# A change to a kernel

A Trainium2 kernel in raw Bass. Each change is traced through the code before it is run; then its result is given, and at the end why.

## The inputs

From the reference program:

~~~python
kernel_name = 'mk_vit_tower_d4_tok_img1024_r4_b042b9'
~~~

The reference program's inputs, by name, type and shape:

~~~text
x: float32 [16, 3, 112, 112]
L0_tok_W1: float32 [768, 256]
L0_tok_b1: float32 [256]
L0_tok_W2: float32 [256, 256]
L0_tok_b2: float32 [256]
L0_attn_Wq: float32 [512, 256]
L0_attn_Wkv_down: float32 [64, 256]
L0_attn_Wk_up: float32 [512, 64]
L0_attn_Wv_up: float32 [512, 64]
L0_attn_Wo: float32 [256, 512]
L0_ffn_Wg: float32 [256, 8]
L0_ffn_Ws1: float32 [256, 512]
L0_ffn_Ws3: float32 [256, 512]
L0_ffn_Ws2: float32 [512, 256]
L0_ffn_We1: float32 [8, 256, 512]
L0_ffn_We3: float32 [8, 256, 512]
L0_ffn_We2: float32 [8, 512, 256]
L1_attn_W1_q: float32 [64, 256]
L1_attn_W2_q: float32 [64, 256]
L1_attn_W1_k: float32 [64, 256]
L1_attn_W2_k: float32 [64, 256]
L1_attn_W_v: float32 [256, 256]
L1_attn_b_v: float32 [256]
L1_attn_W_out: float32 [256, 256]
L1_attn_b_out: float32 [256]
L1_ffn_w1: float32 [1024, 256]
L1_ffn_b1: float32 [1024]
L1_ffn_w2: float32 [256, 1024]
L1_ffn_b2: float32 [256]
L2_attn_Wq: float32 [256, 256]
L2_attn_bq: float32 [256]
L2_attn_Wk: float32 [256, 256]
L2_attn_bk: float32 [256]
L2_attn_Wv: float32 [256, 256]
L2_attn_bv: float32 [256]
L2_attn_Wo: float32 [256, 256]
L2_attn_bo: float32 [256]
L2_attn_conv_w: float32 [16, 16, 3]
L2_attn_conv_b: float32 [16]
L2_ffn_q_proj_w: float32 [128, 256]
L2_ffn_router_w: float32 [48, 128]
L2_ffn_aux_keys: float32 [1024, 128]
L2_ffn_aux_values: float32 [1024, 256]
L2_ffn_reliability_mask: float32 [1024]
L2_ffn_unc_w1: float32 [64, 256]
L2_ffn_unc_b1: float32 [64]
L2_ffn_unc_w2: float32 [1, 64]
L2_ffn_unc_b2: float32 [1]
L2_ffn_gate_w1: float32 []
L2_ffn_gate_bias: float32 []
L3_attn_Wq: float32 [256, 256]
L3_attn_Wk: float32 [256, 256]
L3_attn_Wv: float32 [256, 256]
L3_attn_Wo: float32 [256, 256]
L3_ffn_W_r: float32 [256, 256]
L3_ffn_W_k: float32 [256, 256]
L3_ffn_W_v: float32 [256, 256]
L3_ffn_mu_r: float32 [256]
L3_ffn_mu_k: float32 [256]
~~~

## The kernel

This version passes the check below. Parts that the changes do not touch are left out, as marked.

~~~python
from contextlib import ExitStack
from itertools import zip_longest
import numpy as np
import concourse.bass as bass
from concourse import mybir
ALU = mybir.AluOpType
ACT = mybir.ActivationFunctionType
AX = mybir.AxisListType
F32 = mybir.dt.float32
F16 = mybir.dt.float16
F8 = mybir.dt.float8e4
BF = mybir.dt.bfloat16
U32 = mybir.dt.uint32
P = 128
IMAGES = 16
# ... lines 16 to 18 left out
TILES = IMAGES // PAIR
LANES = 2
STEPS = TILES // LANES
VALID = PAIR * TOK
D = 256
DC = D // P
PATCH = 768
PC = PATCH // P
HEADS = 16
HD = D // HEADS
HPC = P // HD
# ... lines 30 to 37 left out
FF = 512
FFC = FF // P
EXPERTS = 8
BRANCHES = EXPERTS + 1
HALF = IMAGES * TOK // 2
UNITS = FFC * 2
EXPERT_WORDS = 2 * DC * FF + FFC * D
GRAIN = P
SIDES = P // GRAIN
SLOT_TILES = (2 * IMAGES * TOK + EXPERTS * (GRAIN - 1)) // GRAIN * GRAIN // P
GRAINS = SLOT_TILES * SIDES
# ... lines 49 to 54 stand in the diff
QC = QFF // P
KWIN = 8
KOUT = 6
BLOCKS = 9
KPAD = KOUT * BLOCKS + 2
# ... lines 60 to 70 left out
def tile_of(i, lane):
    return i * LANES + lane
def spread(ap, axis, n):
    out = ap.unsqueeze(axis)
    shape = list(out.shape)
    shape[axis] = n
    return out.broadcast_to(shape)
# ... lines 78 to 87 left out
class Chain:
    def __init__(self, eng, own):
        self.eng, self.own = eng, own
    def add(self, ins):
        self.own.n += 1
        ins.then_inc(self.own.sem, 1)
        return self.own.n
    def wait(self, n):
        self.eng.wait_ge(self.own.sem, n)
    def link(self, ins):
        self.wait(self.add(ins))
def lanes(i):
    return range(LANES) if i is not None else ()
# ... lines 101 to 103 left out
def rounds(eng, steps, before):
    through(zip_longest(before, steps(0, None)))
    for i in range(STEPS - 1):
        through(steps(i + 1, i))
    return steps(None, STEPS - 1)
def build(nc, a, out):
    with ExitStack() as ctx:
        def sb(name, shape, dt=F32):
            return ctx.enter_context(nc.sbuf_tensor(name, shape, dt))
        def sem(name):
            return ctx.enter_context(nc.semaphore(name))
        ps = ctx.enter_context(nc.psum_tensor("ps", [P, 8, 512], F32))
        def bank(lane, k):
            return ps[:, 4 * lane + k, :]
        def banks(lane, k, n):
            return ps[:, 4 * lane + k:4 * lane + k + n, :]
        class Carver:
            def __init__(self, base, size, dt=F32):
                self.base, self.size, self.dt, self.at = base, size, dt, 0
            def take(self, shape, dt=F32):
                n = int(np.prod(shape[1:]))
                words = n * mybir.dt.size(dt) // 4
                assert self.at + words <= self.size, (self.at, words, self.size)
                v = self.base[0:shape[0], self.at:self.at + words]
                self.at += words
                if dt != self.dt:
                    v = v.bitcast(dt)
                if len(shape) > 2:
                    names = [f"d{k}" for k in range(len(shape) - 1)]
                    v = v.rearrange(f"p ({' '.join(names)}) -> p {' '.join(names)}",
                                    **{k: s for k, s in zip(names, shape[1:])})
                return v
        experts = sb("experts", [P, EXPERTS * EXPERT_WORDS])
        common = sb("common", [P, EXPERT_WORDS])
        early_words = Carver(experts, EXPERTS * EXPERT_WORDS)
        early_words.at = (EXPERTS - 2) * EXPERT_WORDS
        common_words = Carver(common, EXPERT_WORDS)
        late = Carver(experts, EXPERTS * EXPERT_WORDS)
        homes = {"tokens": early_words, "tokens_out": early_words, "big": early_words, "lines": common_words,
                 "quant": late, "conv": late, "memory": late, "rope": late, "mix": late}
        LATE = ("quant", "conv", "memory", "rope", "mix")
        loads = {}
        def load(group, name, view=None, shape=None, dt=F32):
            src = a[name] if view is None else view
            shape = shape or list(src.shape)
            t = homes[group].take(shape, dt) if group in homes else sb("w_" + name, shape, dt)
            loads.setdefault(group, []).append((t, src))
            return t
# ... lines 152 to 159 left out
        ident = load("gate", "ident")
# ... lines 161 to 165 left out
        wg = load("gate", "gate", chunked("gate"))
        ramp = load("gate", "ramp")
        off_grid = load("gate", "off_grid")
        below = load("gate", "below")
        spill = load("gate", "spill")
        grains = load("gate", "grains")
        earlier_rows = load("gate", "earlier_rows")
        wl = load("lines", "line_w", chunked("line_w"))
        wv1 = load("lines", "line_v", chunked("line_v"))
# ... lines 175 to 183 stand in the diff
        qb2 = load("quant", "q_b2", rows("q_b2"))
        cwq = load("conv", "conv_wq", chunked("conv_wq"))
        cbq = load("conv", "conv_bq")
        cwk = load("conv", "conv_wk", chunked("conv_wk"))
        cbk = load("conv", "conv_bk")
# ... lines 189 to 192 left out
        taps = late.take([P, HEADS, 3])
# ... lines 194 to 202 left out
        rkT = late.take([RDP + 1, SLOTS])
# ... lines 204 to 221 left out
        h = sb("h", [P, TILES, D])
        stat = sb("stat", [P, LANES, nc.vector.BN_STATS_DIM])
        meanvar = sb("meanvar", [P, LANES, 2])
        rstd = sb("rstd", [P, LANES, 2])
        half_power = sb("half_power", [P, 1])
        eps = sb("eps", [P, 1])
        one = sb("one", [P, 1])
        spare = sb("spare", [P, LANES])
        credit = sb("credit", [P, 1])
        spare_late = sb("spare_late", [P, LANES])
        spare_act = sb("spare_act", [P, LANES])
        xn = sb("xn", [P, LANES, D])
        xT = sb("xT", [P, LANES, DC, P])
        vbd = sb("vbd", [P, LANES, PAIR, HPAIRS, 2, VW])
        smax = sb("smax", [P, LANES, HEADS])
        rden = sb("rden", [P, LANES, HEADS])
        on = sb("on", [P, LANES, BIG_D])
        oT = sb("oT", [P, LANES, BIG_C, P])
        y = sb("y", [P, LANES, D])
        padded_words = 3300
        padded = sb("padded", [P, padded_words])
        arena_words = 13600
        arena = sb("arena", [P, arena_words])
        x_slots = nc.dram_tensor("x_slots", [SPILL + 2 * TILES * (P - VALID), D], F32)
        y_slots = nc.dram_tensor("y_slots", [SPILL, D], F32)
        cut = Carver(padded, padded_words)
# ... lines 248 to 273 left out
        room_sems = {"room": sem("room")}
        ROOMS = ("big", "lines", "quant", "conv", "memory", "rope", "mix")
        early, late_part = Own(sem("dve_early")), Own(sem("dve_late"))
        own_pool = Own(sem("pool_own"))
        def all_read(dve, room, steps=STEPS):
            dve.wait_ge(room["room"], room.base + LANES * steps + LANES)
        def norm_stats(dve, s, chain, i, src=h, into=None):
            into = meanvar if into is None else into
            for l in range(LANES):
                n = chain.add(nc.vector.bn_stats(stat[:, l], src[:, tile_of(i, l)] if src is h else src[:, l]))
            chain.wait(n)
            nc.vector.memset(spare[:], 0.0)
            for l in range(LANES):
                nc.vector.bn_aggr(into[:, l], stat[:, l]).then_inc(s["stats"], 1)
        def norm_power(pool, s, i, lane):
            pool.wait_ge(s["stats"], s.done(i, lane))
            nc.gpsimd.tensor_tensor(rstd[:, lane, 0:1], meanvar[:, lane, 1:2], eps[:, 0:1],
                                    ALU.add).then_inc(s["veps"], 1)
            pool.wait_ge(s["veps"], s.done(i, lane))
            nc.gpsimd.tensor_tensor(rstd[:, lane, 1:2], rstd[:, lane, 0:1], half_power[:, 0:1],
                                    ALU.pow).then_inc(s["rstd"], 1)
        def norm_apply(dve, s, i, lane, into=None):
            dve.wait_ge(s["rstd"], s.done(i, lane))
            nc.vector.tensor_scalar(xn[:, lane] if into is None else into[:, tile_of(i, lane)], h[:, tile_of(i, lane)], meanvar[:, lane, 0:1],
                                    rstd[:, lane, 1:2], ALU.subtract, ALU.mult).then_inc(s["xn"], 1)
        def norm_start(dve, s, chain, nxt, into=None):
            if nxt == 0:
                norm_stats(dve, s, chain, nxt)
                for l in range(LANES):
                    norm_apply(dve, s, nxt, l, into)
            if nxt is not None and nxt + 1 < STEPS:
                norm_stats(dve, s, chain, nxt + 1)
        def norm_finish(dve, s, nxt, into=None):
# ... lines 307 to 311 left out
        def norm_powers(pool, s, i):
            for n in ((0, 1) if i == 0 else (i + 1,)):
                if n < STEPS:
                    for l in range(LANES):
                        norm_power(pool, s, n, l)
# ... lines 317 to 390 left out
        def project_out(pe, s, w, i, lane):
# ... lines 392 to 395 left out
            mm.then_inc(s["y_psum"], 1)
        def residual(dve, s, room, chain, bias, i, lane):
            dve.wait_ge(s["y_psum"], s.done(i, lane))
            n = tile_of(i, lane)
            src = bank(lane, 2)[:, 0:D]
            if bias is not None:
                chain.link(nc.vector.tensor_tensor(y[:, lane], src, bias[:], ALU.add))
                src = y[:, lane]
            nc.vector.tensor_tensor(h[:, n], h[:, n], src, ALU.add).then_inc(room["room"], 1)
        def load_group(sp, g):
            for t, src in loads[g]:
                sp.dma_start(t[:], src).then_inc(loaded[g], 16)
# ... lines 408 to 410 left out
        def load_expert(sp, into, x, signal):
            n = 2 * DC * FF
            sp.dma_start(into[:, 0:n], a["moe_up"][x].rearrange("p s c f -> p (s c f)")).then_inc(signal, 16)
            sp.dma_start(into[:, n:EXPERT_WORDS], a["moe_down"][x].rearrange("p f d -> p (f d)")).then_inc(signal, 16)
        def tokens_stage():
# ... lines 416 to 418 left out
            u_psum, hid_ready, y_psum = sem("tok_u"), sem("tok_hid"), sem("tok_y")
            y_room = sem("tok_y_room")
            def sync(sp):
                load_group(sp, "tokens")
                sp.dma_start(patches[:, 0:LANES], a["patches"][:, 0:LANES]).then_inc(first_in, 16)
                load_group(sp, "tokens_out")
                sp.dma_start(patches[:, LANES:TILES], a["patches"][:, LANES:TILES]).then_inc(patches_in, 16)
                for g in ("gate", "big"):
                    load_group(sp, g)
                sp.wait_ge(zeroed, 5)
# ... lines 429 to 433 left out
            def tensor(pe, before):
                need(pe, "tokens")
                def step(i):
# ... lines 437 to 447 left out
                    for l in range(LANES):
# ... lines 449 to 453 left out
                        mm.then_inc(y_psum, 1)
# ... lines 455 to 470 left out
            def vector(dve, before):
                need(dve, "tokens_out")
                with dve.Fori(0, STEPS) as i:
                    for l in range(LANES):
                        dve.wait_ge(y_psum, done(i, l))
# ... lines 476 to 480 left out
                nc.gpsimd.memset(credit[:], 0.0).then_inc(room_sems["room"], LANES)
            return dict(sync=sync, tensor=tensor, scalar=scalar, vector=vector, gpsimd=gpsimd)
        def big_stage():
# ... lines 484 to 498 left out
            def tensor(pe, before):
# ... lines 500 to 516 left out
                def steps(nxt, cur):
# ... lines 518 to 583 left out
                    for l in lanes(cur):
# ... lines 585 to 588 left out
                        mm.then_inc(e["y_psum"], 1)
# ... lines 590 to 630 left out
            def vector(dve, before):
# ... lines 632 to 637 left out
                ones.wait(early.n)
                first, second = Chain(dve, early), Chain(dve, late_part)
                def steps(nxt, cur):
                    if nxt is None:
                        all_read(dve, room, steps=STEPS - 1)
                    norm_start(dve, s, first, nxt)
                    yield
                    for l in lanes(cur):
# ... lines 646 to 648 left out
                        second.link(nc.vector.tensor_reduce(mx, sc, AX.X, ALU.max))
                        nc.vector.tensor_tensor(probs[:, l, :, 0:TOK].rearrange("p (m g) k -> p g m k", g=2), sc,
                                                spread(mx, 3, TOK), ALU.subtract).then_inc(e["shifted"], 1)
# ... lines 652 to 657 left out
                    for l in lanes(cur):
# ... lines 659 to 662 left out
                        second.link(nc.vector.reciprocal(rd, o[:, :, :, RANK]))
                        nc.vector.tensor_tensor(on[:, l].rearrange("p (m g d) -> p g m d", g=2, m=4),
                                                o[:, :, :, 0:RANK], spread(rd, 3, RANK), ALU.mult
# ... lines 666 to 673 left out
                    for l in lanes(cur):
                        dve.wait_ge(e["y_psum"], done(cur, l))
                        nc.vector.tensor_tensor(h[:, tile_of(cur, l)], h[:, tile_of(cur, l)],
                                                bank(l, 3)[:, 0:D], ALU.add).then_inc(room["room"], 1)
                    if nxt is None:
                        all_read(dve, room)
                return rounds(dve, steps, before)
            def gpsimd(pool):
# ... lines 682 to 687 stand in the diff
            xT_all = cut.take([P, TILES, DC, P])
            gated = cut.take([P, 2, HALF])
            gates = cut.take([P, TILES, EXPERTS])
            top = cut.take([P, TILES, 8])
            index = cut.take([P, TILES, 8], U32)
            place = cut.take([P, 2, TILES])
            chosen = cut.take([P, 2, TILES, EXPERTS])
            both = cut.take([P, TILES + 1, EXPERTS], BF)
            earlier16 = cut.take([P, P], BF)
            ones16 = cut.take([P, P], BF)
            left = cut.take([P, EXPERTS])
            filled = cut.take([P, EXPERTS, MOST])
            sizes = cut.take([P, EXPERTS])
            before_it = cut.take([P, EXPERTS, EXPERTS])
            begin = cut.take([P, EXPERTS])
            end = cut.take([P, EXPERTS])
            base = cut.take([P, TILES, EXPERTS])
# ... lines 705 to 723 stand in the diff
            s = Shared(norm_sems, NORMS.index("experts"))
            e = {k: sem("moe_" + k) for k in (
                "logit_psum", "gates", "tables", "both", "rank", "slots", "owner",
# ... lines 727 to 732 stand in the diff
                with eng.Fori(0, STEPS - 1) as i:
                    through(front(i + 1, i))
            def in_half(ap, half):
                n = TILES // 2
                v = ap[:, half * n:(half + 1) * n].rearrange("p t (b s) -> p t b s", b=PAIR)
                return v[:, :, :, 0:TOK]
            def sync(sp):
                sp.wait_ge(room_sems["room"], TILES + LANES)
                for x in range(EXPERTS - 2, EXPERTS):
                    load_expert(sp, expert(x), x, expert_in)
                def fetch(i):
                    if i >= AHEAD:
                        sp.wait_ge(e["xg_psum"], i - AHEAD + 1)
                    sp.dma_start(xg[:, i % AHEAD], x_slots[i * P:(i + 1) * P]).then_inc(xg_in[i % AHEAD], 16)
# ... lines 747 to 758 stand in the diff
            def tensor(pe, before):
                need(pe, "gate")
                def front(i, last):
                    yield
                    for l in range(LANES):
# ... lines 764 to 766 left out
                    for l in range(LANES):
                        pe.wait_ge(s["xT"], s.done(i, l))
                        if last is not None:
                            pe.wait_ge(e["gates"], done(last, l))
                        for c in range(DC):
                            mm = pe.matmul(bank(l, 1)[:, 0:EXPERTS], xT_all[:, tile_of(i, l), c], wg[:, c],
                                           start=(c == 0), stop=(c == DC - 1))
                        mm.then_inc(e["logit_psum"], 1)
                through(zip_longest(before, front(0, None)))
                for i in range(1, STEPS):
# ... lines 777 to 782 stand in the diff
                        pe.wait_ge(e["made"], unit - 1)
                    for side in range(2):
                        for c in range(DC):
                            at = (side * DC + c) * FF + f * P
# ... lines 787 to 808 stand in the diff
                owners = {}
                def half_of(g):
# ... lines 811 to 819 stand in the diff
                    mm.then_inc(e["xg_psum"], 1)
                def up(i):
                    for g in range(SIDES):
# ... lines 823 to 832 stand in the diff
                            for g in range(SIDES):
                                mm = pe.matmul(ps[half_of(g), 4 + 2 * (i % 2) + side, 0:FF], xgT[:, i % 2, c, half_of(g)],
                                               by_expert[:, owners[i * SIDES + g], at:at + FF],
                                               start=(c == 0), stop=(c == DC - 1))
# ... lines 837 to 851 stand in the diff
                            mm = pe.matmul(ps[half_of(g), 1, 0:D], madeT[:, i % 2, f, half_of(g)],
                                           by_expert[:, owners[i * SIDES + g], at:at + D],
                                           start=(f == 0), stop=(f == FFC - 1))
                    mm.then_inc(e["y_psum"], 1)
                turn(0)
                for i in range(SLOT_TILES + 2):
                    if i < SLOT_TILES:
                        up(i)
                    if 1 <= i <= SLOT_TILES:
                        turn_made(i - 1)
                    if i + 1 < SLOT_TILES:
# ... lines 863 to 868 stand in the diff
                    for l in range(LANES):
                        act.wait_ge(s["xT_psum"], s.done(i, l))
                        nc.scalar.copy(xT_all[:, tile_of(i, l)], bank(l, 0)[:, 0:D].rearrange("p (c t) -> p c t", c=DC)
                                       ).then_inc(s["xT"], 1)
                    yield
                    yield
                    for l in range(LANES):
                        act.wait_ge(e["logit_psum"], done(i, l))
                        nc.scalar.activation(gates[:, tile_of(i, l)], bank(l, 1)[:, 0:EXPERTS], ACT.Sigmoid
                                             ).then_inc(e["gates"], 1)
                opening(act, front, before)
                for unit in range(UNITS):
                    act.wait_ge(e["up"], unit + 1)
                    nc.scalar.activation(gated[:, unit % 2], ps[:, 4 + 2 * (unit % 2), 0:HALF], ACT.Silu
                                         ).then_inc(e["silu"], 1)
                def keep(i):
                    act.wait_ge(e["xg_psum"], i + 1)
                    nc.scalar.copy(xgT[:, i % 2], ps[:, 0, 0:D].rearrange("p (c t) -> p c t", c=DC)).then_inc(e["xgT"], 1)
                keep(0)
                for i in range(SLOT_TILES + 1):
                    if i < SLOT_TILES:
                        act.wait_ge(e["up"], UNITS + i + 1)
                        nc.scalar.activation(made[:, i % 2], ps[:, 4 + 2 * (i % 2)], ACT.Silu).then_inc(e["silu"], 1)
                    if i >= 1:
                        act.wait_ge(e["madeT_psum"], i)
                        nc.scalar.copy(madeT[:, (i - 1) % 2], ps[:, 2 + (i - 1) % 2].rearrange("p (f t) -> p f t", f=FFC)
                                       ).then_inc(e["madeT"], 1)
                    if i + 1 < SLOT_TILES:
                        keep(i + 1)
            def vector(dve, before):
                need(dve, "gate")
                first, second = Chain(dve, early), Chain(dve, late_part)
                def steps(nxt, cur):
                    norm_start(dve, s, first, nxt, kept)
                    yield
                    yield
                    for l in lanes(cur):
                        dve.wait_ge(e["gates"], done(cur, l))
                        second.add(nc.vector.max(top[:, tile_of(cur, l)], gates[:, tile_of(cur, l)]))
                    if cur is not None:
                        second.wait(late_part.n)
                    for l in lanes(cur):
                        n = tile_of(cur, l)
                        last = second.add(nc.vector.max_index(index[:, n], top[:, n], gates[:, n]))
                    if nxt is None:
                        second.wait(last)
# ... lines 915 to 919 left out
                chain.link(nc.vector.tensor_tensor(chosen, spread(spread(ramp[:], 1, TILES), 1, 2),
                                                   spread(place, 3, EXPERTS), ALU.is_equal))
                dve.wait_ge(e["tables"], 3)
                nc.vector.tensor_tensor(both[:, 0:TILES], chosen[:, 0], chosen[:, 1], ALU.add).then_inc(e["both"], 1)
                chain.link(nc.vector.tensor_tensor(total, top[:, :, 0], top[:, :, 1], ALU.add))
                chain.link(nc.vector.reciprocal(total, total))
                chain.link(nc.vector.tensor_scalar(total, total, 1.0 / 3.0, None, ALU.mult))
                chain.add(nc.vector.tensor_tensor(share, top[:, :, 0:2].rearrange("p t k -> p k t"), spread(total, 1, 2),
                                                  ALU.mult))
                dve.wait_ge(e["tables"], 4)
                def gate_common(unit):
                    f, half = unit // 2, unit % 2
                    dve.wait_ge(e["silu"], unit + 1)
                    side = ps[:, 4 + 2 * (unit % 2) + 1, 0:HALF].rearrange("p (t b s) -> p t b s", b=PAIR, s=TOK)
# ... lines 934 to 941 stand in the diff
                                                   ALU.is_gt))
                chain.link(nc.vector.tensor_reduce(left, filled, AX.X, ALU.add))
                chain.link(nc.vector.tensor_scalar(sizes, left, float(GRAIN), None, ALU.mult))
                chain.link(nc.vector.tensor_tensor(before_it, spread(sizes, 1, EXPERTS), below[:], ALU.mult))
                chain.link(nc.vector.tensor_reduce(begin, before_it, AX.X, ALU.add))
                chain.link(nc.vector.tensor_tensor(base, ps[:, 2, 0:TILES * EXPERTS].rearrange("p (t x) -> p t x", x=EXPERTS),
                                                   spread(begin, 1, TILES), ALU.add))
                chain.link(nc.vector.tensor_tensor(picked, chosen, spread(base, 1, 2), ALU.mult))
                chain.link(nc.vector.tensor_reduce(slot, picked, AX.X, ALU.add))
                nc.vector.tensor_tensor(slot_in, slot, spill[:], ALU.add).then_inc(e["slots"], 1)
                nc.vector.tensor_copy(slot_out, slot).then_inc(e["slots"], 1)
                chain.link(nc.vector.tensor_tensor(end, begin, sizes, ALU.add))
                chain.link(nc.vector.tensor_tensor(passed, spread(grains[0:1], 2, EXPERTS), spread(end[0:1], 1, GRAINS),
# ... lines 955 to 966 stand in the diff
                        nc.vector.tensor_tensor(made[:, i % 2], made[:, i % 2], ps[:, 4 + 2 * (i % 2) + 1], ALU.mult
# ... lines 968 to 986 stand in the diff
                    norm_powers(pool, s, i)
                nc.gpsimd.tensor_copy(earlier16, earlier_rows[:]).then_inc(e["tables"], 1)
                nc.gpsimd.memset(ones16, 1.0).then_inc(e["tables"], 1)
                nc.gpsimd.memset(both[:, TILES], 0.0).then_inc(e["tables"], 1)
                pads = hidden.rearrange("p f t (b s) -> p (f t b) s", b=PAIR)[:, :, TOK:SLOT]
                nc.gpsimd.memset(pads, 0.0).then_inc(e["tables"], 1)
                pool.wait_ge(e["slots"], 2)
                pool.wait_ge(x_cleared, 16)
                for t in range(TILES):
                    for k in range(2):
                        nc.gpsimd.indirect_dma_start(x_slots[:], bass.IndirectOffsetOnAxis(ap=slot_in[:, k, t:t + 1], axis=0),
# ... lines 998 to 1008 stand in the diff
            cut = Carver(arena, arena_words)
            v = {
                "scores": cut.take([P, LANES, HEADS, KPAD]),
                "probs": cut.take([P, LANES, HEADS, SLOT]),
# ... lines 1013 to 1019 left out
        def lines_stage():
# ... lines 1021 to 1024 left out
            lines = cut.take([P, LANES, 2 * HEADS, LINES])
            squares = cut.take([P, LANES, 2 * HEADS, LINES])
            norms = cut.take([P, LANES, 2 * HEADS])
            s = Shared(norm_sems, NORMS.index("lines"))
            t = Shared(attention_sems, ATTENTIONS.index("lines"))
            room = Shared(room_sems, ROOMS.index("lines"))
            e = {k: sem("line_" + k) for k in ("qk_psum", "qk", "norm", "minors", "clamped", "scale", "lines",
# ... lines 1032 to 1035 left out
            def tensor(pe, before):
                need(pe, "lines")
                def steps(nxt, cur):
# ... lines 1039 to 1072 left out
                    for l in lanes(nxt):
                        pe.wait_ge(e["lines"], done(nxt, l))
                        for g in range(2):
                            mm = pe.transpose(bank(l, 1)[0:LC, g * P:(g + 1) * P],
                                              lines[:, l, g * HEADS:(g + 1) * HEADS].rearrange("p h c -> p (h c)"),
# ... lines 1078 to 1083 left out
            def scalar(act, before):
                need(act, "lines")
# ... lines 1086 to 1112 left out
            def block_keys(eng, e, i, l, b, name):
                eng.wait_ge(e["kT"], done(i, l))
                keys = v["kT"][0:LC, l, 0, SLOT * b:SLOT * b + TOK]
                (nc.vector if name == "kbd_lo" else nc.gpsimd).tensor_tensor(
                    kbd(l)[:, b], spread(keys, 1, HEADS), spread(line_mask[:], 2, TOK),
                    ALU.mult).then_inc(e[name], 1)
            def vector(dve, before):
                need(dve, "lines")
                clear_probs(dve, probs)
                first, second = Chain(dve, early), Chain(dve, late_part)
# ... lines 1123 to 1129 stand in the diff
                        sc = scores[:, l, :, 0:TOK]
                        second.link(nc.vector.tensor_tensor(
                            sc.rearrange("p (g h) k -> p g h k", g=2),
                            banks(l, 2, 2)[:, :, 0:HPC * TOK].rearrange("p g (h k) -> p g h k", h=HPC),
                            spread(spread(causal[:], 1, HPC), 1, 2), ALU.add))
                        softmax_shift(dve, t, second, sc, probs[:, l, :, 0:TOK], cur, l)
                    yield
                    for l in lanes(nxt):
                        dve.wait_ge(e["minors"], done(nxt, l))
                        first.link(nc.vector.tensor_tensor(squares[:, l], lines[:, l], lines[:, l], ALU.mult))
                        nc.vector.tensor_reduce(norms[:, l], squares[:, l], AX.X, ALU.add).then_inc(e["norm"], 1)
                        dve.wait_ge(e["norm"], done(nxt, l))
                        first.link(nc.vector.tensor_scalar(norms[:, l], norms[:, l], 1e-24, None, ALU.max))
                        nc.vector.reciprocal(norms[:, l], norms[:, l]).then_inc(e["clamped"], 1)
                    yield
                    for l in lanes(cur):
                        normalise(dve, t, second, bv1, cur, l)
                    yield
                    for l in lanes(nxt):
                        dve.wait_ge(e["scale"], done(nxt, l))
                        first.add(nc.vector.tensor_tensor(squares[:, l, HEADS:], lines[:, l, HEADS:, ::-1],
                                                          spread(norms[:, l, HEADS:], 2, LINES), ALU.mult))
                        first.link(nc.vector.tensor_tensor(lines[:, l, 0:HEADS], lines[:, l, 0:HEADS],
                                                           spread(norms[:, l, 0:HEADS], 2, LINES), ALU.mult))
                        nc.vector.tensor_copy(lines[:, l, HEADS:], squares[:, l, HEADS:]).then_inc(e["lines"], 1)
# ... lines 1155 to 1171 stand in the diff
                        chain.link(nc.gpsimd.tensor_tensor(outer[:, l], spread(p[:, 0], 3, 4), spread(p[:, 1], 2, 4),
                                                           ALU.mult))
                        o = outer[:, l]
                        at = 0
                        for r in range(3):
                            ins = nc.gpsimd.tensor_tensor(lines[:, l, :, at:at + 3 - r], o[:, :, r, r + 1:4],
                                                          o[:, :, r + 1:4, r], ALU.subtract)
                            at += 3 - r
# ... lines 1180 to 1187 stand in the diff
            w8 = cut.take([P, QC, D], F8)
            b16 = cut.take([P, D], F16)
            y16 = cut.take([P, LANES, D], F16)
            s = Shared(norm_sems, NORMS.index("quant"))
            room = Shared(room_sems, ROOMS.index("quant"))
            e = {k: sem("quant_" + k) for k in ("up_lo", "up_hi", "h_lo", "h_hi", "w8", "y_psum")}
            QH = QC // 2
            def tensor(pe, before):
                need(pe, "quant")
                def steps(nxt, cur):
# ... lines 1198 to 1213 left out
                    for l in lanes(cur):
# ... lines 1215 to 1220 left out
                        mm.then_inc(e["y_psum"], 1)
# ... lines 1222 to 1237 left out
            def vector(dve, before):
                need(dve, "quant")
                first, second = Chain(dve, early), Chain(dve, late_part)
                def steps(nxt, cur):
                    if nxt is None:
                        all_read(dve, room, steps=STEPS - 1)
                    if nxt == 0:
                        norm_stats(dve, s, first, nxt)
                    else:
                        norm_start(dve, s, first, nxt)
# ... lines 1248 to 1255 left out
                    if cur is None:
                        yield
                        yield
                    if nxt == 0:
                        for l in lanes(nxt):
                            norm_apply(dve, s, nxt, l)
# ... lines 1262 to 1276 left out
                    for l in lanes(cur):
                        dve.wait_ge(e["w8"], 2)
                        dve.wait_ge(e["y_psum"], done(cur, l))
# ... lines 1280 to 1289 left out
        def conv_stage():
# ... lines 1291 to 1388 left out
            def block_keys(eng, i, l, c, name):
                eng.wait_ge(e["kpad"], done(i, l))
                (nc.vector if name == "kbd_lo" else nc.gpsimd).tensor_tensor(
                    kbd(l, c), spread(kpad[:, l, c], 3, HPC), spread(spread(head_mask[:], 1, KPAD), 1, PAIR),
                    ALU.mult).then_inc(e[name], 1)
            def vector(dve, before):
# ... lines 1395 to 1400 left out
                chain.wait(n)
                chain.link(nc.vector.tensor_tensor(mix[:, 0], mix[:, 0], mix[:, 1], ALU.add))
                nc.vector.tensor_tensor(mix[:, 0], mix[:, 0], mix[:, 2], ALU.add).then_inc(e["band"], 1)
                first, second = Chain(dve, early), Chain(dve, late_part)
                def steps(nxt, cur):
# ... lines 1406 to 1409 left out
                    for l in lanes(cur):
# ... lines 1411 to 1417 left out
                        second.wait(n)
# ... lines 1419 to 1455 left out
        def memory_stage():
# ... lines 1457 to 1464 left out
            gate = cut.take([P, TILES])
# ... lines 1466 to 1536 left out
            def scalar(act, before):
# ... lines 1538 to 1564 left out
                nc.scalar.activation(gate, flat(logvar), ACT.Sigmoid, scale=scalars[:, 1:2], bias=scalars[:, 2:3]
                                     ).then_inc(e["gate"], 1)
            def vector(dve, before):
                need(dve, "memory")
                first, second = Chain(dve, early), Chain(dve, late_part)
                def steps(nxt, cur):
# ... lines 1571 to 1577 left out
                    for l in lanes(cur):
# ... lines 1579 to 1582 left out
                        second.wait(n)
# ... lines 1584 to 1613 left out
                    if nxt is not None:
                        first.wait(n)
# ... lines 1616 to 1618 left out
                    if nxt is not None:
                        first.wait(n)
# ... lines 1621 to 1626 left out
                    for l in lanes(cur):
                        dve.wait_ge(e["found_psum"], done(cur, l))
                        second.link(nc.vector.reciprocal(total[:, l:l + 1], total[:, l:l + 1]))
                        nc.vector.tensor_scalar(found[:, tile_of(cur, l)], bank(l, 2)[:, 0:D], total[:, l:l + 1], None,
                                                ALU.mult).then_inc(room["room"], 1)
# ... lines 1632 to 1649 left out
                dve.wait_ge(e["gate"], 1)
# ... lines 1651 to 1654 left out
                chain.wait(early.n)
# ... lines 1656 to 1663 left out
        def rope_stage():
# ... lines 1665 to 1745 left out
            def block_keys(eng, i, l, c, name):
                eng.wait_ge(e["kT"], done(i, l))
                (nc.vector if name == "kbd_lo" else nc.gpsimd).tensor_tensor(
                    kbd(l, c), spread(images(v["kT"][:, l, c]), 2, HPC),
                    spread(spread(head_mask[:], 2, TOK), 1, PAIR), ALU.mult).then_inc(e[name], 1)
            def vector(dve, before):
                need(dve, "rope")
                clear_probs(dve, probs)
                first, second = Chain(dve, early), Chain(dve, late_part)
# ... lines 1755 to 1799 left out
        def mix_stage():
# ... lines 1801 to 1818 left out
            def sync(sp):
                with sp.Fori(0, STEPS) as i:
                    for l in range(LANES):
                        for b in range(PAIR):
                            sp.wait_ge(e["h"], done(i, l))
                            sp.dma_start(out[i * (LANES * PAIR) + (PAIR * l + b)],
                                         h[SLOT * b:SLOT * b + TOK, tile_of(i, l)]).then_inc(stored, 16)
                sp.wait_ge(stored, 16 * IMAGES)
# ... lines 1827 to 1871 left out
            def vector(dve, before):
# ... lines 1873 to 1876 left out
                first = Chain(dve, early)
# ... lines 1878 to 1941 left out
def lay_out(x):
# ... lines 1943 to 1956 left out
    up = np.stack([np.concatenate([t["L0_ffn_We1"], t["L0_ffn_Ws1"][None]]),
# ... lines 1958 to 1960 left out
    causal = np.zeros((P, TOK), f)
# ... lines 1962 to 1969 left out
    line_mask = np.zeros((LC, HEADS), f)
    for r in range(LC):
        line_mask[r, r // LINES] = signs[r % LINES]
    head_mask = (np.arange(P)[:, None] // HD == np.arange(HPC)[None]).astype(f)
# ... lines 1974 to 2036 left out
~~~

## The check

Each version is built for the chip and then run in the instruction-level simulator with its race detector on. The run must end, and the outputs must be finite and agree with the reference within bounds. A version can fail by a data race, a semaphore race, a deadlock, NaN or inf, wrong values, a read of memory that it has not written, or a refusal by the build. The simulator fills memory that was never written with NaN and refuses most reads of bytes that still belong to an earlier tile.

## Change 1, to the kernel above

~~~diff
--- before.py
+++ after.py
@@ -49,6 +49,7 @@
 MOST = -(-IMAGES * TOK // GRAIN)
 SPILL = GRAINS * GRAIN
 AHEAD = 4
+EARLY = 3
 LINES = 6
 LC = HEADS * LINES
 QFF = 1024
@@ -175,9 +176,9 @@
         bv1 = load("lines", "line_bv", rows("line_bv"))
         wo1 = load("lines", "line_o", chunked("line_o"))
         bo1 = load("lines", "line_bo", rows("line_bo"))
-        causal = load("lines", "causal")
-        line_mask = load("lines", "line_mask")
-        head_mask = load("lines", "head_mask")
+        causal = load("gate", "causal")
+        line_mask = load("gate", "line_mask")
+        head_mask = load("gate", "head_mask")
         qw1 = load("quant", "q_w1", chunked("q_w1"))
         qb1 = load("quant", "q_b1")
         qw2 = load("quant", "q_w2", chunked("q_w2"))
@@ -682,6 +683,7 @@
                 for i in range(STEPS):
                     norm_powers(pool, s, i)
             return dict(tensor=tensor, scalar=scalar, vector=vector, gpsimd=gpsimd)
+        routed = {}
         def experts_stage():
             cut = Carver(arena, arena_words)
             kept = cut.take([P, TILES, D])
@@ -705,19 +707,20 @@
             picked = cut.take([P, 2, TILES, EXPERTS])
             slot = cut.take([P, 2, TILES])
             slot_in = cut.take([P, 2, TILES], U32)
-            slot_out = cut.take([P, 2, TILES], U32)
+            slot_out = sb("slot_out", [P, 2, TILES], U32)[:]
             passed = cut.take([1, GRAINS, EXPERTS])
             owner = cut.take([1, GRAINS])
             owner_index = cut.take([1, GRAINS], U32)
             total = cut.take([P, TILES])
-            share = cut.take([P, 2, TILES])
+            share = sb("share", [P, 2, TILES])[:]
             assert cut.at <= TILES * PC * P
             cut.at = TILES * PC * P
             hidden = cut.take([P, FFC, TILES, P])
             xg = cut.take([P, AHEAD, D])
-            over = Carver(arena, arena_words)
-            over.at = TILES * PC * P
-            back = over.take([P, 2, TILES, D])
+            back_at = Carver(experts, EXPERTS * EXPERT_WORDS)
+            back_at.at = EXPERTS * EXPERT_WORDS - 2 * TILES * D
+            assert late.at <= back_at.at
+            back = back_at.take([P, 2, TILES, D])
             xgT = xT
             made = on
             madeT = oT
@@ -727,6 +730,7 @@
                 "sent", "xg_psum", "xgT", "up", "silu", "made", "madeT_psum", "madeT", "y_psum", "y")}
             xg_in = [sem(f"moe_xg_in{k}") for k in range(AHEAD)]
             y_out = [sem(f"moe_y_out{k}") for k in range(LANES)]
+            free = (1, 2, 3, 4, 5, 6, 7, 0)
             got = [sem(f"moe_got{i}") for i in range(STEPS)]
             def opening(eng, front, before):
                 through(zip_longest(before, front(0, None)))
@@ -747,12 +751,12 @@
                 sp.wait_ge(e["sent"], 16 * 2 * TILES)
                 for i in range(AHEAD - 1):
                     fetch(i)
-                sp.wait_ge(e["y_psum"], TILES)
+                sp.wait_ge(e["up"], UNITS)
                 load_group(sp, "lines")
                 for i in range(SLOT_TILES):
                     if i + AHEAD - 1 < SLOT_TILES:
                         fetch(i + AHEAD - 1)
-                    sp.wait_ge(e["y"], TILES + i + 1)
+                    sp.wait_ge(e["y"], EARLY + i + 1)
                     sp.dma_start(y_slots[i * P:(i + 1) * P], y[:, i % LANES]).then_inc(y_out[i % LANES], 16)
                 for g in LATE:
                     load_group(sp, g)
@@ -777,6 +781,14 @@
                     through(front(i, i - 1))
                 pe.wait_ge(common_in, 32)
                 pe.wait_ge(e["gates"], TILES)
+                pe.wait_ge(e["tables"], 3)
+                pe.wait_ge(e["both"], 1)
+                n = (TILES + 1) * EXPERTS
+                pe.matmul(ps[:, 2, 0:n], earlier16, both.rearrange("p t x -> p (t x)"), start=True, stop=False)
+                for t in range(TILES):
+                    mm = pe.matmul(ps[:, 2, (t + 1) * EXPERTS:n].rearrange("p (t x) -> p t x", x=EXPERTS),
+                                   ones16, spread(both[:, t], 1, TILES - t), start=False, stop=(t == TILES - 1))
+                mm.then_inc(e["rank"], 1)
                 for unit in range(UNITS):
                     f, half = unit // 2, unit % 2
                     if unit >= 2:
@@ -787,22 +799,15 @@
                             mm = pe.matmul(ps[:, 4 + 2 * (unit % 2) + side, 0:HALF], common[:, at:at + P],
                                            in_half(xT_all[:, :, c], half), start=(c == 0), stop=(c == DC - 1))
                     mm.then_inc(e["up"], 1)
-                    if unit == 1:
-                        pe.wait_ge(e["tables"], 3)
-                        pe.wait_ge(e["both"], 1)
-                        n = (TILES + 1) * EXPERTS
-                        pe.matmul(ps[:, 2, 0:n], earlier16, both.rearrange("p t x -> p (t x)"), start=True, stop=False)
-                        for t in range(TILES):
-                            mm = pe.matmul(ps[:, 2, (t + 1) * EXPERTS:n].rearrange("p (t x) -> p t x", x=EXPERTS),
-                                           ones16, spread(both[:, t], 1, TILES - t), start=False, stop=(t == TILES - 1))
-                        mm.then_inc(e["rank"], 1)
-                for t in range(TILES):
-                    pe.wait_ge(e["made"], UNITS)
+                def common_down(t):
                     for f in range(FFC):
                         at = 2 * DC * FF + f * D
-                        mm = pe.matmul(ps[:, t, 0:D], hidden[:, f, t], common[:, at:at + D],
+                        mm = pe.matmul(ps[:, free[t], 0:D], hidden[:, f, t], common[:, at:at + D],
                                        start=(f == 0), stop=(f == FFC - 1))
                     mm.then_inc(e["y_psum"], 1)
+                pe.wait_ge(e["made"], UNITS)
+                for t in range(EARLY):
+                    common_down(t)
                 pe.wait_ge(e["owner"], 1)
                 pe.wait_ge(expert_in, 32 * EXPERTS)
                 by_expert = experts[:].rearrange("p (x w) -> p x w", x=EXPERTS)
@@ -811,9 +816,7 @@
                     return slice(g * GRAIN, (g + 1) * GRAIN)
                 def turn(i):
                     pe.wait_ge(xg_in[i % AHEAD], 16 * (i // AHEAD + 1))
-                    if i == 0:
-                        pe.wait_ge(e["y"], 1)
-                    else:
+                    if i > 0:
                         pe.wait_ge(e["xgT"], i)
                     for c in range(DC):
                         mm = pe.transpose(ps[:, 0, c * P:(c + 1) * P], xg[:, i % AHEAD, c * P:(c + 1) * P], ident[:])
@@ -823,10 +826,7 @@
                         n = i * SIDES + g
                         owners[n] = pe.value_load(owner_index[0:1, n:n + 1], min_val=0, max_val=EXPERTS - 1)
                     pe.wait_ge(e["xgT"], i + 1)
-                    if i < 2:
-                        pe.wait_ge(e["y"], TILES)
-                    else:
-                        pe.wait_ge(e["made"], UNITS + i - 1)
+                    pe.wait_ge(e["made"], UNITS + i - 1)
                     for side in range(2):
                         for c in range(DC):
                             at = (side * DC + c) * FF
@@ -837,15 +837,16 @@
                     mm.then_inc(e["up"], 1)
                 def turn_made(i):
                     pe.wait_ge(e["made"], UNITS + i + 1)
-                    if i >= 2:
+                    if i < 2:
+                        pe.wait_ge(e["y"], EARLY)
+                    else:
                         pe.wait_ge(e["madeT"], i - 1)
                     for f in range(FFC):
                         mm = pe.transpose(ps[:, 2 + i % 2, f * P:(f + 1) * P], made[:, i % 2, f * P:(f + 1) * P], ident[:])
                     mm.then_inc(e["madeT_psum"], 1)
                 def down(i):
                     pe.wait_ge(e["madeT"], i + 1)
-                    if i >= 1:
-                        pe.wait_ge(e["y"], TILES + i)
+                    pe.wait_ge(e["y"], EARLY + i)
                     for f in range(FFC):
                         at = 2 * DC * FF + f * D
                         for g in range(SIDES):
@@ -863,6 +864,8 @@
                         turn(i + 1)
                     if i >= 2:
                         down(i - 2)
+                for t in range(EARLY, TILES):
+                    common_down(t)
             def scalar(act, before):
                 need(act, "gate")
                 def front(i, last):
@@ -934,8 +937,6 @@
                     nc.vector.tensor_tensor(in_half(hidden[:, f], half),
                                             gated[:, unit % 2].rearrange("p (t b s) -> p t b s", b=PAIR, s=TOK),
                                             side, ALU.mult).then_inc(e["made"], 1)
-                gate_common(0)
-                gate_common(1)
                 dve.wait_ge(e["rank"], 1)
                 counts = ps[:, 2, TILES * EXPERTS:(TILES + 1) * EXPERTS]
                 chain.link(nc.vector.tensor_tensor(filled, spread(counts, 2, MOST), spread(grains[:, 0:MOST], 1, EXPERTS),
@@ -955,12 +956,14 @@
                                                    ALU.is_ge))
                 chain.link(nc.vector.tensor_reduce(owner, passed, AX.X, ALU.add))
                 nc.vector.tensor_scalar(owner_index, owner, float(EXPERTS - 1), None, ALU.min).then_inc(e["owner"], 1)
-                for unit in range(2, UNITS):
+                for unit in range(UNITS):
                     gate_common(unit)
-                for t in range(TILES):
-                    dve.wait_ge(e["y_psum"], t + 1)
-                    nc.vector.scalar_tensor_tensor(out=h[:, t], in0=ps[:, t, 0:D], scalar=1.0 / 3.0, in1=h[:, t],
+                def add_common(t, tiles):
+                    dve.wait_ge(e["y_psum"], tiles + t + 1)
+                    nc.vector.scalar_tensor_tensor(out=h[:, t], in0=ps[:, free[t], 0:D], scalar=1.0 / 3.0, in1=h[:, t],
                                                    op0=ALU.mult, op1=ALU.add).then_inc(e["y"], 1)
+                for t in range(EARLY):
+                    add_common(t, 0)
                 for i in range(SLOT_TILES + 2):
                     if i < SLOT_TILES:
                         dve.wait_ge(e["silu"], UNITS + i + 1)
@@ -968,19 +971,13 @@
                                                 ).then_inc(e["made"], 1)
                     if i >= 2:
                         n = i - 2
-                        dve.wait_ge(e["y_psum"], TILES + n + 1)
+                        dve.wait_ge(e["y_psum"], EARLY + n + 1)
                         if n >= LANES:
                             dve.wait_ge(y_out[n % LANES], 16 * (n // LANES))
                         nc.vector.tensor_copy(y[:, n % LANES], ps[:, 1, 0:D]).then_inc(e["y"], 1)
-                dve.wait_ge(e["y"], TILES)
-                for t in range(0, TILES, LANES):
-                    dve.wait_ge(got[t // LANES], 16 * 2 * LANES)
-                    for k in range(2):
-                        for l in range(LANES):
-                            n = chain.add(nc.vector.scalar_tensor_tensor(
-                                out=h[:, t + l], in0=back[:, k, t + l], scalar=share[:, k, t + l:t + l + 1],
-                                in1=h[:, t + l], op0=ALU.mult, op1=ALU.add))
-                        chain.wait(n)
+                for t in range(EARLY, TILES):
+                    add_common(t, SLOT_TILES)
+                dve.wait_ge(e["y"], SLOT_TILES + TILES)
             def gpsimd(pool):
                 need(pool, "gate")
                 for i in range(STEPS):
@@ -998,11 +995,23 @@
                                                      kept[:, t], None).then_inc(e["sent"], 16)
                 for k in range(LANES):
                     pool.wait_ge(y_out[k], 16 * SLOT_TILES // LANES)
-                for t in range(TILES):
+            def fetch_back(pool, i):
+                for l in range(LANES):
                     for k in range(2):
+                        t = tile_of(i, l)
                         nc.gpsimd.indirect_dma_start(back[:, k, t], None, y_slots[:],
                                                      bass.IndirectOffsetOnAxis(ap=slot_out[:, k, t:t + 1], axis=0)
-                                                     ).then_inc(got[t // LANES], 16)
+                                                     ).then_inc(got[i], 16)
+            def add_back(dve, chain, i):
+                dve.wait_ge(got[i], 16 * 2 * LANES)
+                for k in range(2):
+                    for l in range(LANES):
+                        t = tile_of(i, l)
+                        n = chain.add(nc.vector.scalar_tensor_tensor(
+                            out=h[:, t], in0=back[:, k, t], scalar=share[:, k, t:t + 1], in1=h[:, t],
+                            op0=ALU.mult, op1=ALU.add))
+                    chain.wait(n)
+            routed["fetch"], routed["add"] = fetch_back, add_back
             return dict(sync=sync, tensor=tensor, scalar=scalar, vector=vector, gpsimd=gpsimd)
         second_words = LANES * (HEADS * (KPAD + SLOT) + HPAIRS * P)
         def small_buffers():
@@ -1123,7 +1132,11 @@
                 def steps(nxt, cur):
                     if nxt is None:
                         all_read(dve, room, steps=STEPS - 1)
-                    norm_start(dve, s, first, nxt)
+                    if nxt == 0:
+                        routed["add"](dve, first, 0)
+                        norm_stats(dve, s, first, 0)
+                        for l in lanes(nxt):
+                            norm_apply(dve, s, nxt, l)
                     yield
                     for l in lanes(cur):
                         dve.wait_ge(t["scores"], t.done(cur, l))
@@ -1155,17 +1168,23 @@
                     for l in lanes(nxt):
                         block_keys(dve, e, nxt, l, 0, "kbd_lo")
                     yield
+                    if nxt is not None and nxt + 1 < STEPS:
+                        routed["add"](dve, first, nxt + 1)
+                        norm_stats(dve, s, first, nxt + 1)
+                    for l in lanes(cur):
+                        residual(dve, t, room, second, bo1, cur, l)
                     norm_finish(dve, s, nxt)
-                    for l in lanes(cur):
-                        residual(dve, t, room, second, bo1, cur, l)
                     if nxt is None:
                         all_read(dve, room)
                 return rounds(dve, steps, before)
             def gpsimd(pool):
                 need(pool, "lines")
                 chain = Chain(pool, own_pool)
+                routed["fetch"](pool, 0)
+                routed["fetch"](pool, 1)
+                for l in range(LANES):
+                    norm_power(pool, s, 0, l)
                 for i in range(STEPS):
-                    norm_powers(pool, s, i)
                     for l in range(LANES):
                         pool.wait_ge(e["qk"], done(i, l))
                         p = flat[:, l].rearrange("p (s h c) -> p s h c", s=2, c=4)
@@ -1180,8 +1199,15 @@
                             if r < 2:
                                 chain.add(ins)
                         ins.then_inc(e["minors"], 1)
+                    if i == 0:
+                        routed["fetch"](pool, 2)
                     for l in range(LANES):
                         block_keys(pool, e, i, l, 1, "kbd_hi")
+                    if i == 0:
+                        routed["fetch"](pool, 3)
+                    if i + 1 < STEPS:
+                        for l in range(LANES):
+                            norm_power(pool, s, i + 1, l)
             return dict(tensor=tensor, scalar=scalar, vector=vector, gpsimd=gpsimd)
         def quant_stage():
             cut = late
~~~

### Trace

1. Hunks, in order.
 - `EARLY = 3` is new.
 - `causal`, `line_mask` and `head_mask` go from group "lines" (carved from `common`) to "gate" (own SBUF tensors).
 - `routed = {}` is new.
 - `slot_out` and `share` leave the arena for own tensors. `back` leaves the arena for the last 2*8*256 = 4096 words of `experts`.
 - `free = (1,2,3,4,5,6,7,0)` maps common tiles to banks.
 - Sync loads "lines" after `up` >= UNITS; y stores wait EARLY+i+1.
 - PE: rank matmuls before the units; three common tiles early and five at the end; waits in turn/up/turn_made/down renumbered.
 - DVE: gate units after the slot arithmetic; `add_common` split; add-back removed from experts.
 - Pool: `fetch_back` and `add_back` published in `routed`.
 - Lines: vector and Pool run the fetches, adds, stats and powers step by step.

2. Constants: TILES = 8, LANES = 2, STEPS = 4, UNITS = 8, EXPERT_WORDS = 2048+1024 = 3072, SIDES = 1. SLOT_TILES is written S.

3. Can "lines" land in `common` while late `common_down` still reads it? Down weights are words 2048..3071 (`at = 2 * DC * FF + f * D`); up weights are 0..2047. The lines group holds wl, wv1, bv1, wo1, bo1. `lines` has 2*HEADS rows formed from `flat` as (s=2, h=32, c=4), so line_w appears to have 256 columns: wl = 512, wv1 = 512, bv1 = 256, wo1 = 512, bo1 = 256, total 2048. This ends exactly below the down weights, and the three masks that would have crossed have moved out. The up reads are over at `sp.wait_ge(e["up"], UNITS)`, since each unit's increment is on its last matmul and the Trainium skill (TensorE page) has matmuls complete in program order. Closed, on the inferred line_w width.

4. Moved masks: who loads them, and who waits? Sync loads "gate" in tokens_stage. DVE and Pool each run `need(..., "gate")` in experts_stage before lines, conv and rope. The bodies of `need` are left out. SBUF growth is TOK+16+8+32 words per partition, well under 1 KiB; the total cannot be formed (VW, HPAIRS and others unseen).

5. Rank moved up. PE waits gates >= 8, tables >= 3, both >= 1, then writes bank 2. DVE signals `both` before waiting `rank`, and Pool's tables need neither, so there is no cycle. DVE reads bank 2 (counts, base) through chain.link and then runs gate_common 0..7. PE units 0 and 1 need no made; units 2.. wait made >= unit-1, which DVE reaches after the slot work. Sync's wait for up >= 8 depends only on these. No cycle.

6. Early common tiles use banks 1, 2, 3. Bank 1's logits are read (gates >= 8). Bank 2's rank reads precede gate_common in DVE order with completion waits, and PE waits made >= 8. Bank 3 last belonged to the big stage, whose residual reads precede the experts' normalisation of the same tiles. Free.

7. `turn(0)` now writes bank 0 with no y wait. The bank's last content was xn transposes, copied out by ScalarE with increment `xT`; PE waited `s["xT"]` for every tile. No common tile occupies bank 0 before the end. Closed.

8. `up(i)`: i=0 waits made >= 7 for banks 4,5 (unit 6); i=1 waits made >= 8 for banks 6,7 (unit 7); i=2 waits made >= 9, DVE having multiplied slot tile 0, which itself came after silu. PE already had made >= 8. Order holds.

9. `turn_made(0)` and (1) write banks 2 and 3 after y >= 3, so the three early adds have read them. `down(0)` writes bank 1 at y >= 3; `down(i)` at y >= 3+i, that is after copy i-1. Middle trip i=5: y = 8 is three adds plus five copies (0..4). Last, i = S-1: y >= S+2. Right.

10. y_psum: 3 early, S downs, 5 late. DVE waits 1,2,3; then 3+n+1; then S+t+1 for t=3..7, that is S+4..S+8. Producer at tile t: 3+S+(t-3)+1 = S+t+1. Equal. y ends at 3+S+5 = S+8, matching `dve.wait_ge(e["y"], SLOT_TILES + TILES)`. Sync's EARLY+i+1 is copy i. All y increments come from DVE in order.

11. Late tiles write banks 4,5,6,7,0. Has everyone finished with those? turn_made(S-1) waited made >= UNITS+S, covering ScalarE's and DVE's reads of 4..7; up(S-1) waited xgT >= S, covering bank 0. DVE reads one bank per tile, none reused by PE until lines, whose first transposes need xn from DVE. `hidden` is intact: xg begins after it at word 10240, and `back` no longer overlays it.

12. `back` occupies experts words 20480..24575, within the weights of experts 6 and 7. Pool waits both `y_out` totals before any fetch; those follow stores, copies, y_psum and hence all PE weight reads. LATE loads stay below by `assert late.at <= back_at.at`. Can later takes from `late` (`cut = late` in quant) pass 20480? Such growth would first meet k=0, tile 0, consumed at the start of lines; late.at itself cannot be summed from the printed lines. It stays a residual doubt.

13. `slot_out` and `share` must survive lines' arena writes; own tensors do. Pool waited slots >= 2. `share` was added to the chain, and later links waited higher counts. `clear_probs` writes the arena after y = S+8: hidden is read, kept has been sent (sync waited `sent` before xg), and owner_index was loaded before the ups. Closed.

14. `y` buffer in lines' residual: DVE waited got[0], which follows Pool's y_out waits. Stores are done.

15. got[i]: four DMAs of 16 = 64 = 16*2*LANES; only the full total is waited. This respects the skill's DMA warning that partial counts prove nothing. Fetches 0 and 1 go up front, 2 after step 0's minors, 3 after step 0's keys. DVE round nxt=1 needs got[2], nxt=2 needs got[3]. Available.

16. Lines round 0: add 0, stats 0; Pool powers 0; apply 0. End: add 1, stats 1, `norm_finish`, which waits powers 1. Pool issues those after kbd_hi of step 0, needing qk and kT of step 0 only, all from xn(0). Round 2 is alike; at nxt=3 no further add; nxt=None none. Stats count 2 per step for all four steps, and Pool takes 0 then i+1. No cycle.

17. Does residual before `norm_finish` stall PE? Residual waits y_psum of cur, while xn(nxt+1) belongs to PE's next round. PE's lines body is left out, but nothing printed consumes xn ahead. meanvar/rstd reuse: stats(i+1) follows apply(i) on DVE, where `chain.wait(n)` on the later `bn_stats` covers apply(i) before `bn_aggr` rewrites meanvar, and Pool rewrites rstd only after stats(i+1). RAW on h: `chain.wait(n)` after each k pair, before bn_stats.

18. Weighing: no ordering fault, miscount or cycle shows. The riskiest new access is loading lines weights into `common` under late common_down, closed by the 2048-word sum and `sp.wait_ge(e["up"], UNITS)`. The remaining risks are the unseen SBUF total and the later takes from `late`. The forecast is a pass.

Verdict before the run: it passes the check (chance of passing: 80 in 100).

### Result

The version passed the check. It also gave the right result on a Trainium2 chip.

## Why change 1 passed

A near version failed with a data race:

~~~text
RaceCondition: Single-core race (core 0)
WRITE(arena) without proper synchronization with prior op WRITE(arena) that updates moe_got0 to 32, but this WRITE only waited on moe_got0 >= 0. The prior op is SDMA packets on SWDGE queue 0 (qPoolDynamic) engines 0,1,2,3,4,5,6,7,8,9,10,11,12,13,14,15 (#17 on engine 0).
Prior Instruction I-422 :  PL DMACopy out=[dt.float32@arena_set+2048:[[13600, 128], [1, 256]]] in=[dt.float32@y_slots_set:[[256, 2560], [1, 256]], dt.uint32@arena_set+5764:[[13600, 128], [1, 1]], R[Pool_last_index_420]] queue=qPoolDynamic mode=Copy oob_is_err=True cce_op=AluOpType.bypass single_packet=False ant_dge_precooked=False  update:S[moe_got0]+=16
[cut]
~~~

From that version to this one:

~~~diff
--- before.py
+++ after.py
@@ -708,15 +708,18 @@
             slot = cut.take([P, 2, TILES])
             slot_in = cut.take([P, 2, TILES], U32)
-            slot_out = cut.take([P, 2, TILES], U32)
+            slot_out = sb("slot_out", [P, 2, TILES], U32)[:]
             passed = cut.take([1, GRAINS, EXPERTS])
             owner = cut.take([1, GRAINS])
             owner_index = cut.take([1, GRAINS], U32)
             total = cut.take([P, TILES])
-            share = cut.take([P, 2, TILES])
+            share = sb("share", [P, 2, TILES])[:]
             assert cut.at <= TILES * PC * P
             cut.at = TILES * PC * P
             hidden = cut.take([P, FFC, TILES, P])
             xg = cut.take([P, AHEAD, D])
-            back = Carver(arena, arena_words).take([P, 2, TILES, D])
+            back_at = Carver(experts, EXPERTS * EXPERT_WORDS)
+            back_at.at = EXPERTS * EXPERT_WORDS - 2 * TILES * D
+            assert late.at <= back_at.at
+            back = back_at.take([P, 2, TILES, D])
             xgT = xT
             made = on
~~~

The easiest place to break was `back`. The gathers now run inside the lines stage, while that stage writes its own arena buffers, so their destination must lie outside the arena. The near version placed it at the arena's start, by `back = Carver(arena, arena_words).take(...)`. Its message names I-422 writing `arena_set+2048`, which is `back[:, 1, 0]` (k=1, 1 * 8 * 256 words), with `moe_got0` at 32. Another arena WRITE had waited only on `moe_got0 >= 0`. That writer is cut from the message; likely it fills a lines-stage buffer.

This version takes `back` from `experts`, words 20480 to 24575. PE's weight reads there are over, because Pool waits `16 * SLOT_TILES // LANES` on each `y_out`. Those stores follow the y copies, which follow every `down`. The loads of `LATE` stay below by `assert late.at <= back_at.at`.

`slot_out` sat in the arena too (`arena_set+5764` in the message), and it and `share` are used during lines. Both now have tensors of their own. No run shows those two moves alone.

The deciding rule comes from the message: a write over a DMA's destination must be ordered after that DMA's completion, for instance by a wait on that DMA's semaphore, and that write had waited only for 0. The DMA page adds that the data has landed only at the full count; in both versions `add_back` waits 64 = `16 * 2 * LANES`.

The trace in hindsight. Step 12 met the place that the near run broke: `back` in spent expert weights. Step 13's moves of `slot_out` and `share` are sound, but no run tests them alone. Neither step said that a `back` left in the arena would race with another arena write, which is what the near run showed; step 18 ranked the `common` load as riskier.

The doubt of step 12 about later takes from `late`, the SBUF total of step 4 and the width guess of step 3 met no failure in the check or in the chip's result. Steps 3, 7, 16 and 17 leaned on left-out lines (the line_w width, the xn transposes, `norm_finish`, PE's lines body).

To carry over. When a gather is moved into a later stage, check that its destination, its index tensor and every operand of its consumer lie outside the buffers which that stage carves anew, and that the new home's last readers are waited for.
